# A change to a kernel

A Trainium2 kernel in Tile for eight cores. Each change is traced through the code before it is run; then its result is given, and at the end why.

## The inputs

From the reference program:

~~~python
kernel_name = 'mk_sandwich_d1_jaxref_r4_604cac'
~~~

The reference program's inputs, by name, type and shape, before any split over the cores:

~~~text
L0_attn_x: bfloat16 [8, 512, 256]
L0_attn_log_A_real: bfloat16 [256, 64]
L0_attn_A_imag: bfloat16 [256, 64]
L0_attn_C_re: bfloat16 [256, 64]
L0_attn_C_im: bfloat16 [256, 64]
L0_attn_log_dt: bfloat16 [256]
L0_attn_D: bfloat16 [256]
L0_attn_ln_w: bfloat16 [256]
L0_attn_ln_b: bfloat16 [256]
L0_ffn_ln_g: bfloat16 [256]
L0_ffn_ln_b: bfloat16 [256]
L0_ffn_rW: bfloat16 [256, 8]
L0_ffn_rb: bfloat16 [8]
L0_ffn_W1: bfloat16 [8, 256, 512]
L0_ffn_b1: bfloat16 [8, 512]
L0_ffn_W2: bfloat16 [8, 512, 256]
L0_ffn_b2: bfloat16 [8, 256]
~~~

## The kernel

This version passes the check below.

~~~python
import contextlib
import numpy as np
import ml_dtypes
from concourse import bass, mybir
F32 = mybir.dt.float32
BF16 = mybir.dt.bfloat16
ALU = mybir.AluOpType
ACT = mybir.ActivationFunctionType
GROUPS = [list(range(8))]
CORES = ("core_a", "core_b", "hbm")
EPS = 1e-5
TWO_PI = 2.0 * np.pi
MAGIC = float(1.5 * 2**23)
def input_shard_spec():
    h = (CORES, None)
    return {
        "L0_attn_x": (CORES, None, None),
        "L0_attn_log_A_real": h,
        "L0_attn_A_imag": h,
        "L0_attn_C_re": h,
        "L0_attn_C_im": h,
        "L0_attn_log_dt": (CORES,),
        "L0_attn_D": (CORES,),
    }
def _bf(a):
    return np.ascontiguousarray(a).astype(ml_dtypes.bfloat16)
def _fwd(pos):
    f = np.arange(128)[None, :].astype(np.float64)
    re = np.cos(TWO_PI * f * pos / 256)
    im = -np.sin(TWO_PI * f * pos / 256)
    im[:, 0] = np.cos(np.pi * pos[:, 0])
    return np.concatenate([re, im], axis=1)
def _c0():
    c = np.zeros((128, 84))
    c[:32, 0:32] = np.eye(32)
    c[:, 32:48] = 32.0 * np.arange(16)
    c[:, 48] = 1.0
    c[:, 49:81] = np.arange(32)
    return _bf(c)
def _cdft():
    m = np.arange(128)[:, None].astype(np.float64)
    f = m
    mt = m.T
    g1 = 2 * np.cos(TWO_PI * f * mt / 256) / 256
    g1[0] = 1.0 / 256
    g2 = -g1
    g2[0] = np.cos(np.pi * mt[0]) / 256
    g3 = -2 * np.sin(TWO_PI * f * mt / 256) / 256
    g3[0] = 0
    return _bf(np.concatenate([_fwd(m), g1, g2, g3, np.eye(128)], axis=1))
def _cph():
    b = np.arange(32)[:, None].astype(np.float64)
    c = np.zeros((64, 4, 256))
    for o in range(4):
        c[:32, o] = _fwd(128.0 + 32 * o + b)
        c[32:, o] = _fwd(32.0 * o + b)
    return _bf(c.reshape(64, 1024))
def kernel(tc, ins, outs):
    nc = tc.nc
    V, S, G, T = nc.vector, nc.scalar, nc.gpsimd, nc.tensor
    I = {k.replace("L0_attn_", "a_").replace("L0_ffn_", "f_"): v for k, v in ins.items()}
    out = outs[0]
    c0_d = nc.inline_tensor(_c0(), name="c0t")
    cd_d = nc.inline_tensor(_cdft(), name="cdft")
    cp_d = nc.inline_tensor(_cph(), name="cph")
    with (
        tc.sbuf_pool(name="sb", bufs=1) as sb,
        tc.sbuf_pool(name="wk", bufs=2) as wk,
        tc.psum_pool(name="psA", bufs=3) as psA,
        tc.psum_pool(name="psB", bufs=2) as psB,
        tc.psum_pool(name="psC", bufs=2) as psC,
        tc.psum_pool(name="psY", bufs=1) as psY,
    ):
        def pa(shape, dt=F32, name="pa"):
            return psA.tile(shape, dt, name=name, tag="A")
        def pb(shape, dt=F32, name="pb"):
            return psB.tile(shape, dt, name=name, tag="B")
        def py(shape, dt=F32, name="py"):
            return psY.tile(shape, dt, name=name, tag="Y")
        def pc(shape, dt=F32, name="pc"):
            return psC.tile(shape, dt, name=name, tag="C")
        def st(shape, dt=F32, name="t"):
            return sb.tile(shape, dt, name=name, tag=name)
        prm = [st([32, 64], BF16, f"prm{i}") for i in range(4)]
        c0 = st([128, 84], BF16, "c0")
        ldt = st([128, 16], BF16, "ldt")
        x = st([128, 4, 256], BF16, "x")
        dd = st([64, 32], BF16, "dd")
        cd = st([128, 768], BF16, "cd")
        cp = st([64, 4, 256], BF16, "cp")
        nc.gpsimd.dma_start(
            out=ldt[:], in_=I["a_log_dt"][:].rearrange("(g d) -> g d", g=2).unsqueeze(1).to_broadcast([2, 64, 16])
        )
        nc.sync.dma_start(out=prm[0][:], in_=I["a_log_A_real"][:, :])
        nc.scalar.dma_start(out=c0[:], in_=c0_d[:, :])
        nc.sync.dma_start(out=prm[1][:], in_=I["a_A_imag"][:, :])
        nc.sync.dma_start(out=prm[2][:], in_=I["a_C_re"][:, :])
        nc.sync.dma_start(out=prm[3][:], in_=I["a_C_im"][:, :])
        nc.gpsimd.dma_start(out=x[:], in_=I["a_x"][0].rearrange("(c p) h -> p c h", p=128))
        nc.sync.dma_start(out=cd[:], in_=cd_d[:, :])
        nc.sync.dma_start(out=cp[:], in_=cp_d[:, :].rearrange("p (o f) -> p o f", o=4))
        nc.sync.dma_start(out=dd[32:33, :], in_=I["a_D"][:].unsqueeze(0))
        lnw = st([128, 256], BF16, "lnw")
        lnb = st([128, 256], BF16, "lnb")
        nc.sync.dma_start(out=lnw[:], in_=I["a_ln_w"][:].partition_broadcast(128))
        nc.sync.dma_start(out=lnb[:], in_=I["a_ln_b"][:].partition_broadcast(128))
        bt = st([36, 128], BF16, "bt")
        nc.sync.dma_start(out=bt[0:32, :], in_=I["f_b1"][:, :].rearrange("e (j p) -> (e j) p", p=128))
        nc.sync.dma_start(out=bt[32:34, :], in_=I["f_ln_g"][:].rearrange("(k p) -> k p", p=128))
        nc.sync.dma_start(out=bt[34:36, :], in_=I["f_ln_b"][:].rearrange("(k p) -> k p", p=128))
        b2 = st([8, 256], BF16, "b2")
        nc.sync.dma_start(out=b2[:], in_=I["f_b2"][:, :])
        rw = st([128, 2, 8], BF16, "rw")
        nc.sync.dma_start(out=rw[:], in_=I["f_rW"][:, :].rearrange("(k p) e -> p k e", p=128))
        rb = st([128, 8], BF16, "rb")
        nc.sync.dma_start(out=rb[:], in_=I["f_rb"][:].partition_broadcast(128))
        w = st([128, 8, 2048], BF16, "w")
        w1 = w[:, :, 0:1024].rearrange("p e (k f) -> p e k f", k=2)
        w2 = w[:, :, 1024:2048].rearrange("p e (j h) -> p e j h", j=4)
        first = 3
        def weights(lo, hi):
            for e in range(lo, hi):
                nc.sync.dma_start(out=w1[:, e], in_=I["f_W1"][e].rearrange("(k p) f -> p k f", p=128))
                nc.sync.dma_start(out=w2[:, e], in_=I["f_W2"][e].rearrange("(j p) h -> p j h", p=128))
        weights(0, first)
        id32 = c0[0:32, 0:32]
        fa = cd[:, 0:256]
        g1, g2, g3, ident = (cd[:, 256 + 128 * i : 384 + 128 * i] for i in range(4))
        halfpi = st([128, 1], name="halfpi")
        V.memset(halfpi[:], TWO_PI / 4)
        mhalf = st([128, 4], name="mhalf")
        V.memset(mhalf[:], -0.5)
        dum = st([128, 4], name="dum")
        order = contextlib.ExitStack()
        ET = mybir.EngineType
        pool_order = contextlib.ExitStack()
        pool_order.enter_context(tc.manual_schedule(engines={ET.Pool}))
        order.enter_context(tc.manual_schedule(engines={ET.DVE, ET.Activation}))
        S.activation(dum[:, 0:1], halfpi[:], ACT.Exp)
        def warm(k, after=None):
            with tc.issue_after(after.ins) if after is not None else contextlib.nullcontext():
                p = pa([128, 256], name="warm")
                for _ in range(k):
                    mm = T.matmul(p[:], lhsT=cd[:, 0:128], rhs=cd[:, 0:256], start=True, stop=True)
            return mm
        last_inv = [None]
        def stats(src, name, n):
            mv = st([128, n, 2], name=name + "mv")
            for i in range(n):
                s6 = wk.tile([128, 6], F32, name=name + "s6", tag="s6", bufs=8)
                V.bn_stats(s6[:], src(i))
                V.bn_aggr(mv[:, i, :], s6[:])
            return mv
        last_pow = [None]
        def rsq(mv, name, n, scale=1.0, eps=EPS):
            r = st([128, n], name=name + "r")
            ve = st([128, n], name=name + "ve")
            V.tensor_scalar(ve[:], mv[:, :, 1], scale, eps, ALU.mult, ALU.add)
            last_pow[0] = G.tensor_tensor(r[:], ve[:], mhalf[:, 0:n], ALU.pow)
            return r
        pT = pc([128, 4, 16], name="pT")
        pT2 = pc([128, 4, 16], name="pT2")
        for i in range(4):
            for g in range(2):
                T.matmul(
                    (pT if i < 2 else pT2)[64 * g : 64 * g + 64, i, :],
                    lhsT=prm[i][:],
                    rhs=id32[:, 16 * g : 16 * g + 16],
                    start=True,
                    stop=True,
                )
        dt = st([128, 16], name="dt")
        S.activation(dt[:], ldt[:], ACT.Exp)
        ea = st([128, 16], name="ea")
        S.activation(ea[:], pT[:, 0, :], ACT.Exp)
        u = st([128, 16], name="u")
        V.scalar_tensor_tensor(u[:], pT[:, 1, :], 1.0 / TWO_PI, dt[:], ALU.mult, ALU.mult)
        dre = st([128, 16], name="dre")
        V.scalar_tensor_tensor(dre[:], ea[:], -1.0, dt[:], ALU.mult, ALU.mult)
        warm(34)
        lo, hi = slice(0, 17), slice(17, 49)
        def outer(eng, dst, src, part):
            n = part.stop - part.start
            eng.tensor_tensor(
                dst[:, :, part],
                src[:].unsqueeze(2).to_broadcast([128, 16, n]),
                c0[:, 32 + part.start : 32 + part.stop].unsqueeze(1).to_broadcast([128, 16, n]),
                ALU.mult,
            )
        t = st([128, 16, 49], name="tph")
        ra = st([128, 16, 49], name="ra")
        E = st([128, 16, 49], name="E")
        rr = st([128, 16, 49], name="rr")
        f = st([128, 16, 49], name="f")
        af = st([128, 16, 49], name="af")
        cs = st([128, 2, 16, 49], name="cs")
        outer(G, ra, dre, hi)
        outer(V, ra, dre, lo)
        c4 = st([128, 3, 16], name="c4")
        S.copy(c4[:, 0, :], pT[:, 1, :])
        S.copy(c4[:, 1:3, :], pT2[:, 2:4, :])
        aimc, cr, ci = (c4[:, i, :] for i in range(3))
        S.activation(E[:, :, lo], ra[:, :, lo], ACT.Exp)
        S.activation(E[:, :, hi], ra[:, :, hi], ACT.Exp)
        for part in (lo, hi):
            outer(V, t, u, part)
        for part in (lo, hi):
            V.tensor_scalar(rr[:, :, part], t[:, :, part], MAGIC, None, ALU.add)
        for part in (lo, hi):
            V.scalar_tensor_tensor(f[:, :, part], rr[:, :, part], MAGIC, t[:, :, part], ALU.subtract, ALU.subtract)
        a2 = st([128, 2, 16], name="a2")
        G.tensor_tensor(a2[:, 0, :], ea[:], ea[:], ALU.mult)
        G.tensor_tensor(a2[:, 1, :], aimc, aimc, ALU.mult)
        den = st([128, 16], name="den")
        G.tensor_tensor(den[:], a2[:, 0, :], a2[:, 1, :], ALU.add)
        inv = st([128, 16], name="inv")
        V.reciprocal(inv[:], den[:])
        q = st([128, 4, 16], name="q")
        G.tensor_tensor(q[:, 0, :], ci, aimc, ALU.mult)
        G.tensor_tensor(q[:, 1, :], cr, ea[:], ALU.mult)
        G.tensor_tensor(q[:, 2, :], ci, ea[:], ALU.mult)
        G.tensor_tensor(q[:, 3, :], cr, aimc, ALU.mult)
        qq = st([128, 2, 16], name="qq")
        G.tensor_tensor(qq[:, 0, :], q[:, 0, :], q[:, 1, :], ALU.subtract)
        G.tensor_tensor(qq[:, 1, :], q[:, 2, :], q[:, 3, :], ALU.add)
        qri = st([128, 2, 16], name="qri")
        G.tensor_tensor(qri[:], qq[:], inv[:].unsqueeze(1).to_broadcast([128, 2, 16]), ALU.mult)
        for part in (lo, hi):
            V.scalar_tensor_tensor(af[:, :, part], f[:, :, part], -1.0, f[:, :, part], ALU.mult, ALU.max)
        turn = -TWO_PI * (1 - 1e-6)
        for part in (lo, hi):
            S.activation(cs[:, 1, :, part], f[:, :, part], ACT.Sin, scale=turn)
            S.activation(cs[:, 0, :, part], af[:, :, part], ACT.Sin, bias=halfpi[:], scale=turn)
        S.activation(dum[:, 2:3], cs[:, 0, 0, 48:49], ACT.Gelu)
        mv1 = st([128, 4, 2], name="mv1")
        def xstats(cs_):
            for c in cs_:
                s6 = wk.tile([128, 6], F32, name="s6", tag="s6", bufs=8)
                V.bn_stats(s6[:], x[:, c, :])
                V.bn_aggr(mv1[:, c, :], s6[:])
        ecs = st([128, 2, 16, 17], name="ecs")
        R = st([128, 2, 16, 2, 32], BF16, "R")
        for c in (1, 0):
            V.tensor_tensor(ecs[:, c], cs[:, c, :, lo], E[:, :, lo], ALU.mult)
        G.tensor_tensor(R[:, 1, :, 0], cs[:, 1, :, hi], E[:, :, hi], ALU.mult)
        S.copy(R[:, 1, :, 1], R[:, 1, :, 0])
        G.tensor_tensor(R[:, 0, 0:10, 0], cs[:, 0, 0:10, hi], E[:, 0:10, hi], ALU.mult)
        nr = ecs[:, 0, :, 16:17].rearrange("p h o -> p o h").to_broadcast([128, 2, 16])
        ni = ecs[:, 1, :, 16:17].rearrange("p h o -> p o h").to_broadcast([128, 2, 16])
        al = st([128, 2, 2, 16], name="al")
        V.tensor_tensor(al[:, 1], ni, qri[:], ALU.mult)
        V.scalar_tensor_tensor(al[:, 0], nr, 1.0, qri[:], ALU.subtract, ALU.mult)
        V.tensor_scalar(al[:], al[:], 2.0, None, ALU.mult)
        ab = st([128, 2, 16], name="ab")
        V.tensor_tensor(ab[:, 0, :], al[:, 0, 0, :], al[:, 1, 1, :], ALU.add)
        V.tensor_tensor(ab[:, 1, :], al[:, 1, 0, :], al[:, 0, 1, :], ALU.subtract)
        V.tensor_tensor(R[:, 0, 10:16, 0], cs[:, 0, 10:16, hi], E[:, 10:16, hi], ALU.mult)
        S.copy(R[:, 0, :, 1], R[:, 0, :, 0])
        m1 = st([128, 2, 16, 16], name="m1")
        m2 = st([128, 2, 16, 16], name="m2")
        for i, m in enumerate((m1, m2)):
            V.tensor_tensor(
                m[:], ecs[:, :, :, 0:16], ab[:, i, :].unsqueeze(1).unsqueeze(3).to_broadcast([128, 2, 16, 16]), ALU.mult
            )
        L = st([128, 2, 16, 16], BF16, "L")
        V.tensor_tensor(L[:, 0], m1[:, 0], m2[:, 1], ALU.subtract)
        V.scalar_tensor_tensor(L[:, 1], m1[:, 1], -1.0, m2[:, 0], ALU.mult, ALU.subtract)
        dd1 = st([64, 32], BF16, "dd1")
        G.tensor_scalar(dd1[32:33, :], dd[32:33, :], 1.0, None, ALU.add)
        kb = st([64, 16, 32], BF16, "kb")
        G.memset(kb[0:32, 0:4, :], 0.0)
        x1 = st([128, 4, 256], BF16, "x1")
        def xnorm(cs_):
            for c in cs_:
                V.tensor_scalar(
                    x1[:, c, :], x[:, c, :], mv1[:, c, 0:1], r1[c // 2][:, c % 2 : c % 2 + 1], ALU.subtract, ALU.mult
                )
        pk = [pc([64, 16, 16], name=f"pk{g}") for g in range(2)]
        for h in range(16):
            for g in range(2):
                rows = slice(64 * g, 64 * g + 64)
                for c in range(2):
                    mm = T.matmul(
                        pk[g][:, h, :],
                        lhsT=R[rows, c, h].rearrange("p g b -> p (g b)"),
                        rhs=L[rows, c, h, :],
                        start=(c == 0),
                        stop=(c == 1),
                    )
                    last_inv[0] = mm
        warm(7, last_inv[0])
        r1 = {}
        def r1s(half):
            cs_ = slice(2 * half, 2 * half + 2)
            r1[half] = rsq(mv1[:, cs_], f"n1{half}", 2)
        xstats((0, 1))
        r1s(0)
        for g in range(2):
            hs = slice(16 * g, 16 * g + 16)
            V.tensor_copy(kb[0:32, 4:16, hs], pk[g][0:32, :, 0:12].rearrange("p h a -> p a h"))
            hs = slice(16 - 16 * g, 32 - 16 * g)
            S.copy(kb[32:64, :, hs], pk[1 - g][32:64].rearrange("p h a -> p a h"))
        pf = [pc([128, 128], name=f"pf{c}") for c in range(2)]
        for c in range(2):
            for o in range(4):
                T.matmul(
                    pf[c][:],
                    lhsT=cp[:, o, c * 128 : c * 128 + 128],
                    rhs=kb[:, o : o + 13 : 4, :],
                    start=(o == 0),
                    stop=False,
                    skip_group_check=True,
                )
            T.matmul(
                pf[c][:, 0:32],
                lhsT=cp[32:33, 0, c * 128 : c * 128 + 128],
                rhs=dd1[32:33, :],
                start=False,
                stop=True,
                skip_group_check=True,
            )
        xf = st([128, 3, 4, 256], BF16, "xf")
        def spectrum(half):
            hs = slice(2 * half, 2 * half + 2)
            for c in range(2):
                p = pc([128, 2, 256], name="pxf")
                last_inv[0] = T.matmul(p[:], lhsT=fa[:, c * 128 : c * 128 + 128], rhs=x1[:, hs, :], start=True, stop=True)
                S.copy(xf[:, c, hs, :], p[:])
            G.tensor_copy(xf[:, 2, hs, :], xf[:, 0, hs, :])
        ks = st([128, 2, 128], BF16, "ks")
        xnorm((0, 1))
        V.tensor_copy(ks[:, 0], pf[0][:])
        S.copy(ks[:, 1], pf[1][:])
        xstats((2, 3))
        vx = st([128, 4], name="vx")
        V.tensor_scalar(vx[:], mv1[:, :, 1], 1.0 + EPS, EPS * EPS, ALU.mult, ALU.add)
        kall = st([128, 8, 256], BF16, "kall")
        with tc.collective(replica_groups=GROUPS, shared_outs=[kall[:]], sems=1) as cc:
            (recv,) = cc.sems
            inc = cc.remote_dma_broadcast_einops(
                kall[:], ks[:].rearrange("p c n -> p (c n)"), remote_sem=recv, repeat="R p f -> S p R f"
            )
            cc.wait_inc(recv, inc, acquire=[kall[:]])
        spectrum(0)
        warm(12, last_inv[0])
        r1s(1)
        xnorm((2, 3))
        S.copy(w[0:1, first:8, 0:2048:1024], kall[0:1, 0 : 8 - first, 0:2])
        weights(first, 8)
        pbt = pa([128, 36], name="pbt")
        T.matmul(pbt[:], lhsT=bt[:], rhs=ident[0:36, 0:36], start=True, stop=True)
        cols = st([128, 36], name="cols")
        S.copy(cols[:], pbt[:])
        kv = kall[:].rearrange("p r (c d h) -> p c d r h", c=2, d=4)
        x2 = st([128, 4, 256], F32, "x2")
        acc = st([128, 4, 256], F32, "acc")
        inverse = ((g1, g2), (g3, g3))
        def conv(c0_, n, bank=py):
            ybox = []
            def yt():
                if not ybox:
                    ybox.append(bank([128, n, 256], name="y"))
                return ybox[0]
            last = c0_ + n - 1
            steps, psteps = [], []
            def products(d, w, c, pr, lo, k):
                (G if d >= 2 else V).tensor_tensor(
                    pr[:, c].rearrange("p n (r h) -> p n r h", r=8),
                    xf[:, w + c, lo : lo + k, :].rearrange("p n (r h) -> p n r h", r=8),
                    kv[:, c, d].unsqueeze(1).to_broadcast([128, k, 8, 32]),
                    ALU.mult,
                )
            def pair(d, w, pr, lo):
                (G if d >= 2 else V).tensor_tensor(
                    pr[:, :, 0].rearrange("p c (r h) -> p c r h", r=8),
                    xf[:, w : w + 2, lo, :].rearrange("p c (r h) -> p c r h", r=8),
                    kv[:, :, d],
                    ALU.mult,
                )
            def invert(d, w, c, pr, k):
                last_inv[0] = T.matmul(
                    yt()[:, n - k : n, :],
                    lhsT=inverse[w][c],
                    rhs=pr[:, c],
                    start=(d == 0 and w == 0 and c == 0),
                    stop=(d == last and w == 1 and c == 1),
                    skip_group_check=True,
                )
            def step(d, w, c, box):
                put = deferred.append if d >= 2 else lambda f: f()
                lo = max(c0_ - d, 0)
                k = last - d - lo + 1
                if c == 0:
                    box.append(wk.tile([128, 2, k, 256], BF16, name="pr", tag=f"pr{k}{d >= 2}", bufs=6))
                pr = box[0]
                if k == 1:
                    if c == 0:
                        pair(d, w, pr, lo)
                        for c_ in range(2):
                            put(lambda c_=c_: invert(d, w, c_, pr, k))
                else:
                    products(d, w, c, pr, lo, k)
                    put(lambda: invert(d, w, c, pr, k))
            for d in range(last + 1):
                k = last - d - max(c0_ - d, 0) + 1
                for w in range(2):
                    box = []
                    for c in range(2 if k > 1 else 1):
                        (psteps if d >= 2 else steps).append(lambda d=d, w=w, c=c, box=box: step(d, w, c, box))
            return yt, steps, psteps
        pending = []
        later, starts, weights_of = {}, {}, {}
        ppending, deferred = [], []
        def pfill(k):
            for _ in range(min(k, len(ppending))):
                ppending.pop(0)()
        def fill(k):
            for _ in range(min(k, len(pending))):
                pending.pop(0)()
        def chain(c0_, n, yt, nm, zT, z_lo=0):
            def moments(src, what):
                mv = st([128, n, 2], name=nm + what + "mv")
                s6 = [wk.tile([128, 6], F32, name=nm + "s6", tag="s6", bufs=8) for _ in range(n)]
                for i in range(n):
                    V.bn_stats(s6[i][:], src(i))
                yield
                for i in range(n):
                    V.bn_aggr(mv[:, i, :], s6[i][:])
                yield
                return mv
            y = yt()
            mv2 = yield from moments(lambda i: y[:, i, :], "n2")
            r2 = rsq(mv2, nm + "n2", n)
            yield
            tt = st([128, n, 256], F32, nm + "tt")
            for i in range(n):
                V.scalar_tensor_tensor(tt[:, i, :], y[:, i, :], mv2[:, i, 0:1], lnw[:], ALU.subtract, ALU.mult)
            yield
            for i in range(n):
                V.scalar_tensor_tensor(tt[:, i, :], tt[:, i, :], r2[:, i : i + 1], lnb[:], ALU.mult, ALU.add)
            yield
            mv3 = yield from moments(lambda i: tt[:, i, :], "n3")
            r3 = rsq(mv3, nm + "n3", n)
            v3 = st([128, n], name=nm + "v3")
            V.tensor_scalar(v3[:], mv3[:, :, 1], 1.0 + EPS, None, ALU.mult)
            yield
            cov = st([128, n], name=nm + "cov")
            c2 = st([128, n], name=nm + "c2")
            for i in range(n):
                junk = wk.tile([128, 256], BF16, name="junk", tag="junk", bufs=2)
                V.scalar_tensor_tensor(
                    junk[:],
                    x[:, c0_ + i, :],
                    mv1[:, c0_ + i, 0:1],
                    tt[:, i, :],
                    ALU.subtract,
                    ALU.mult,
                    accum_out=cov[:, i : i + 1],
                )
            yield
            V.tensor_scalar(c2[:], cov[:], 2.0 * (1.0 + EPS) / 256, None, ALU.mult)
            yield
            ve4 = st([128, n], name=nm + "ve4")
            for i in range(n):
                ri, k = r3[:, i : i + 1], slice(i, i + 1)
                V.scalar_tensor_tensor(v3[:, k], v3[:, k], ri, c2[:, k], ALU.mult, ALU.add)
            yield
            for i in range(n):
                ri, k = r3[:, i : i + 1], slice(i, i + 1)
                V.scalar_tensor_tensor(ve4[:, k], v3[:, k], ri, vx[:, c0_ + i : c0_ + i + 1], ALU.mult, ALU.add)
            r4b = st([128, n], name=nm + "r4b")
            G.tensor_tensor(r4b[:], ve4[:], mhalf[:, 0:n], ALU.pow)
            yield
            xs = st([128, n, 256], F32, nm + "xs")
            m4 = st([128, n], name=nm + "m4")
            for i in range(n):
                ri = r3[:, i : i + 1]
                V.scalar_tensor_tensor(xs[:, i, :], tt[:, i, :], ri, x[:, c0_ + i, :], ALU.mult, ALU.add)
            yield
            for i in range(n):
                ri = r3[:, i : i + 1]
                V.scalar_tensor_tensor(
                    m4[:, i : i + 1], mv3[:, i, 0:1], ri, mv1[:, c0_ + i, 0:1], ALU.mult, ALU.add
                )
            yield
            z0 = st([128, n, 256], BF16, nm + "z0")
            for i in range(n):
                V.tensor_scalar(z0[:, i, :], xs[:, i, :], m4[:, i : i + 1], r4b[:, i : i + 1], ALU.subtract, ALU.mult)
            for k in range(2):
                pz = pc([128, n * 128], BF16, name="pz")
                for i in range(n):
                    T.transpose(pz[:, i * 128 : i * 128 + 128], z0[:, i, k * 128 : k * 128 + 128], ident)
                S.activation(
                    zT[:, k, z_lo : z_lo + n * 128],
                    pz[:],
                    ACT.Identity,
                    bias=cols[:, 34 + k : 35 + k],
                    scale=cols[:, 32 + k : 33 + k],
                )
            yield
            v4 = st([128, n], name=nm + "v4")
            V.tensor_scalar(v4[:], ve4[:], 1.0 / (1.0 + EPS), EPS - EPS * EPS / (1.0 + EPS), ALU.mult, ALU.add)
            r4 = st([128, n], name=nm + "r4")
            G.tensor_tensor(r4[:], v4[:], mhalf[:, 0:n], ALU.pow)
            def start(eng=G):
                for i in range(n):
                    eng.tensor_scalar(
                        acc[:, c0_ + i, :], xs[:, i, :], m4[:, i : i + 1], r4[:, i : i + 1], ALU.subtract, ALU.mult
                    )
            def residual():
                c3 = st([128, n], name=nm + "c3")
                G.tensor_tensor(c3[:], mv3[:, :, 0], r3[:], ALU.mult)
                for i in range(n):
                    G.tensor_scalar(x2[:, c0_ + i, :], xs[:, i, :], c3[:, i : i + 1], None, ALU.subtract)
            later[nm] = residual
            starts[nm] = start
            yield
        def router(c0_, n, zT, z_lo, nm):
            pl = pc([128, n, 8], name="pl")
            for i in range(n):
                for k in range(2):
                    T.matmul(
                        pl[:, i, :],
                        lhsT=zT[:, k, z_lo + i * 128 : z_lo + i * 128 + 128],
                        rhs=rw[:, k, :],
                        start=(k == 0),
                        stop=(k == 1),
                    )
            sp = [128, n, 8]
            lg = st(sp, name=nm + "lg")
            V.tensor_tensor(lg[:], pl[:], rb[:].unsqueeze(1).to_broadcast(sp), ALU.add)
            yield
            mx = st(sp, name=nm + "mx")
            for i in range(n):
                V.max(mx[:, i, :], lg[:, i, :])
            yield
            sh = st(sp, name=nm + "sh")
            V.tensor_tensor(sh[:], lg[:], mx[:, :, 0:1].to_broadcast(sp), ALU.subtract)
            th = st(sp, name=nm + "th")
            S.activation(th[:], sh[:], ACT.Tanh, scale=0.5)
            yield
            om = st(sp, name=nm + "om")
            V.tensor_scalar(om[:], th[:], -1.0, 1.0, ALU.mult, ALU.add)
            yield
            V.reciprocal(om[:], om[:])
            yield
            ex = st(sp, name=nm + "ex")
            em = st(sp, name=nm + "em")
            Z = st([128, n], name=nm + "Z")
            s2 = st([128, n], name=nm + "s2")
            for i in range(n):
                V.scalar_tensor_tensor(ex[:, i], th[:, i], 1.0, om[:, i], ALU.add, ALU.mult, accum_out=Z[:, i : i + 1])
            yield
            for i in range(n):
                V.scalar_tensor_tensor(
                    em[:, i], lg[:, i], mx[:, i, 1:2], ex[:, i], ALU.is_ge, ALU.mult, accum_out=s2[:, i : i + 1]
                )
            yield
            dn = st([128, n], name=nm + "dn")
            V.scalar_tensor_tensor(dn[:], Z[:], 1e-8, s2[:], ALU.mult, ALU.max)
            yield
            V.reciprocal(dn[:], dn[:])
            yield
            wt = st(sp, name=nm + "wt")
            V.tensor_tensor(wt[:], em[:], dn[:].unsqueeze(2).to_broadcast(sp), ALU.mult)
            weights_of[nm] = wt
            yield
        def turned(n, wt, nm):
            wtb = st([128, n, 8], BF16, nm + "wtb")
            V.tensor_copy(wtb[:], wt[:])
            pw = pc([8, n * 128], BF16, name="pw")
            for i in range(n):
                T.transpose(pw[:, i * 128 : i * 128 + 128], wtb[:, i, :], ident)
            wT = st([8, n * 128], BF16, nm + "wT")
            V.tensor_copy(wT[:], pw[:])
            return wT
        def bias2(c0_, n, wT):
            for k in range(c0_, c0_ + n):
                if f"p{k}" in later:
                    later[f"p{k}"]()
            pq = pc([128, n, 256], name="pq")
            for i in range(n):
                T.matmul(pq[:, i, :], lhsT=wT[:, i * 128 : i * 128 + 128], rhs=b2[:], start=True, stop=True)
            hs = slice(c0_, c0_ + n)
            V.tensor_tensor(acc[:, hs, :], acc[:, hs, :], pq[:], ALU.add)
        wb = st([128, 8, 128], BF16, "wb")
        def spread(wT):
            for lo, hi in ((0, 4), (4, 8)):
                p = pc([128, hi - lo, 128], name="pwb")
                for e in range(lo, hi):
                    T.matmul(
                        p[:, e - lo, :], lhsT=id32[0:8, e : e + 1].to_broadcast([8, 128]), rhs=wT, start=True, stop=True
                    )
                V.tensor_copy(wb[:, lo:hi, :], p[:])
        def scale(e, hid, eng=G):
            h = wk.tile([128, 4, 128], BF16, name="hidw", tag="hidw", bufs=8)
            eng.tensor_tensor(h[:], hid[:, :, 128:256], wb[:, e, :].unsqueeze(1).to_broadcast([128, 4, 128]), ALU.mult)
            return h
        hi3 = st([128, 256], BF16, "hi3")
        def base():
            G.tensor_copy(hi3[:], acc[:, 3, :])
        last_hidden = [None]
        def hidden(e, zT, lo=0, hi=256, hid=None):
            if hid is None:
                hid = wk.tile([128, 4, 256], BF16, name="hid", tag="hid", bufs=8)
            for j in range(4):
                ph = pa([128, 256], name="ph")[:, 0 : hi - lo]
                for k in range(2):
                    last_hidden[0] = T.matmul(
                        ph, lhsT=w1[:, e, k, j * 128 : j * 128 + 128], rhs=zT[:, k, lo:hi], start=(k == 0), stop=(k == 1)
                    )
                S.activation(hid[:, j, lo:hi], ph, ACT.Gelu, bias=cols[:, e * 4 + j : e * 4 + j + 1])
            return hid
        def hidden1(e, zT, lo, hid=None):
            if hid is None:
                hid = wk.tile([128, 4, 256], BF16, name="hid", tag="hid", bufs=8)
            ph = pa([128, 4, 128], name="ph1")
            T.matmul(
                ph[:],
                lhsT=bt[0:32, :],
                rhs=id32[:, 4 * e : 4 * e + 4].unsqueeze(2).to_broadcast([32, 4, 128]),
                start=True,
                stop=False,
                skip_group_check=True,
            )
            for j in range(4):
                for k in range(2):
                    last_hidden[0] = T.matmul(
                        ph[:, j],
                        lhsT=w1[:, e, k, j * 128 : j * 128 + 128],
                        rhs=zT[:, k, lo : lo + 128],
                        start=False,
                        stop=(k == 1),
                        skip_group_check=True,
                    )
            S.activation(hid[:, :, lo : lo + 128], ph[:], ACT.Gelu)
            return hid
        def project(c0_, i, e, hid, wt, late=False, turns=None):
            bank = pa if late else pb
            if turns is not None:
                bank = (pb, pb, py)[turns[0] % 3]
                turns[0] += 1
            po = bank([128, 256], name="po")
            for j in range(4):
                mm = T.matmul(po[:], lhsT=hid[:, j, i * 128 : i * 128 + 128], rhs=w2[:, e, j, :], start=(j == 0), stop=(j == 3))
            we = wt[:, i, e : e + 1]
            a = acc[:, c0_ + i, :]
            V.scalar_tensor_tensor(a, po[:], we, a, ALU.mult, ALU.add)
            return mm
        ov = out[:, :, :].rearrange("b (c p) h -> p b c h", p=128)
        epst = st([128, 1], name="epst")
        V.memset(epst[:], EPS)
        every = [st([128, 8, n * 256], BF16, f"every{i}") for i, n in enumerate((2, 1, 1))]
        parts = ((slice(0, 128),), (slice(0, 64), slice(64, 128)), [slice(32 * k, 32 * k + 32) for k in range(4)])
        def finish(i, c0_, n):
            nm = f"c{c0_}"
            if i < 2:
                mv5 = stats(lambda k: acc[:, c0_ + k, :], nm + "n5", n)
            else:
                mv5 = st([128, 1, 2], name="mv5")
                s65 = st([128, 2, 6], name="s65")
                for h in range(2):
                    V.bn_stats(s65[:, h, :], last[h][:])
                V.bn_aggr(mv5[:, 0, :], s65[:].rearrange("p h s -> p (h s)"))
            if i == 2:
                sd = st([128, 1], name="sd")
                S.activation(sd[:], mv5[:, 0, 1:2], ACT.Sqrt, bias=epst[:])
                r5 = st([128, 1], name="r5")
            else:
                r5 = rsq(mv5, nm + "n5", n)
            for k in range(n):
                a = acc[:, c0_ + k, :]
                for src, half in ((a, slice(0, 256)),) if i < 2 else zip(last, spans):
                    V.tensor_scalar(acc[:, c0_ + k, half], src[:], mv5[:, k, 0:1], None, ALU.subtract)
            if i == 2:
                V.reciprocal(r5[:], sd[:])
            yield
            fin = st([128, n, 256], BF16, nm + "fin")
            for k in range(n):
                c = c0_ + k
                V.scalar_tensor_tensor(fin[:, k], acc[:, c, :], r5[:, k : k + 1], x2[:, c, :], ALU.mult, ALU.add)
            ev = every[i]
            first_sem = sum(len(p) for p in parts[:i])
            sems = cc.sems[first_sem : first_sem + len(parts[i])]
            incs = [
                cc.remote_dma_broadcast_einops(
                    ev[rows], fin[rows].rearrange("p c h -> p (c h)"), remote_sem=recv, repeat="R p f -> S p R f"
                )
                for rows, recv in zip(parts[i], sems)
            ]
            for rows, recv, inc, queue in zip(parts[i], sems, incs, (nc.sync, nc.scalar if i == 2 else nc.sync) * 2):
                cc.wait_inc(recv, inc, acquire=[ev[rows]])
                evv = ev[rows].rearrange("p b (c h) -> p b c h", c=n)
                for k in range(n):
                    queue.dma_start(out=ov[rows, :, c0_ + k], in_=evv[:, :, k])
            yield
        zA = st([128, 2, 256], BF16, "zA")
        zB = st([128, 2, 256], BF16, "zB")
        y, steps, _ = conv(0, 1)
        for f_ in steps:
            f_()
        spectrum(1)
        y1, steps1, _ = conv(1, 1, pb)
        y2, steps, ppending = conv(2, 2)
        chains = {"a": chain(0, 1, y, "p0", zA), "b": chain(1, 1, y1, "p1", zA, 128)}
        def interleave(turns):
            for turn in turns:
                if turn in chains:
                    next(chains[turn], None)
                elif turn == "c":
                    steps1.pop(0)()
                elif turn == "y":
                    steps.pop(0)()
                elif turn == "p":
                    ppending.pop(0)()
                elif turn == "r":
                    next(route)
                elif turn == "0":
                    starts["p0"](V)
                else:
                    warm(18, last_inv[0])
        route = router(0, 1, zA, 0, "r0")
        interleave("ccaaapacacwaaaababaabpaaabbbbrbbrbrbbbbapprrbryryr0yryrb")
        starts["p1"](V)
        interleave("p" * len(ppending))
        order.close()
        cc = order.enter_context(
            tc.collective(replica_groups=GROUPS, shared_outs=[ev[:] for ev in every], sems=7)
        )
        wt0 = weights_of["r0"]
        hids = [hidden(e, zA, 0, 128) for e in range(3)]
        for _ in router(1, 1, zA, 128, "r1"):
            pass
        wt1 = weights_of["r1"]
        early = 3
        for e in range(early):
            project(0, 0, e, hids[e], wt0)
        for e in range(early):
            hidden(e, zA, 128, 256, hids[e])
        interleave("y" * len(steps))
        def both(e):
            project(0, 0, e, hids[e], wt0, turns=three)
            project(1, 0, e, hids[e][:, :, 128:256], wt1, turns=three)
        three = [0]
        for e in range(early):
            project(1, 0, e, hids[e][:, :, 128:256], wt1)
        with tc.issue_after(last_hidden[0].ins):
            for f_ in deferred:
                f_()
        for _ in chain(2, 2, y2, "p2", zB):
            pass
        starts["p2"]()
        for e in range(early, 8):
            hids.append(hidden(e, zA))
            both(e)
        bias2(0, 1, turned(1, wt0, "r0"))
        bias2(1, 1, turned(1, wt1, "r1"))
        for _ in router(2, 2, zB, 0, "r2"):
            pass
        wt1 = weights_of["r2"]
        spans = (slice(0, 192), slice(192, 256))
        last = []
        def gather_experts(h, es):
            half = spans[h]
            if es is None:
                last.append((py, pc)[h]([128, half.stop - half.start], name=f"last{h}"))
                T.matmul(last[h][:], lhsT=ident, rhs=hi3[:, half], start=True, stop=False, skip_group_check=True)
                T.matmul(last[h][:], lhsT=w3, rhs=b2[:, half], start=False, stop=False, skip_group_check=True)
                return
            for e in range(*es):
                for j in range(4):
                    T.matmul(
                        last[h][:],
                        lhsT=scaled[e][:, j, :],
                        rhs=w2[:, e, j, half],
                        start=False,
                        stop=(e == 7 and j == 3),
                        skip_group_check=True,
                    )
        with tc.manual_schedule(engines={ET.DVE}):
            wT = turned(2, wt1, "r2")
            w3 = wT[:, 128:256]
            fin0 = finish(0, 0, 2)
            next(fin0)
            hids = [hidden(0, zB)]
            project(2, 0, 0, hids[0], wt1, turns=three)
            spread(w3)
            base()
            next(fin0)
            scaled = {}
            on_dve = (1, 3, 6, 7)
            for e in range(1, 8):
                split = e >= 6
                if e - 1 not in on_dve:
                    scaled[e - 1] = scale(e - 1, hids[e - 1])
                hids.append(hidden(e, zB, 0, 128) if split else hidden(e, zB))
                project(2, 0, e, hids[e], wt1, turns=three if e < 5 else None)
                if e in on_dve and not split:
                    scaled[e] = scale(e, hids[e], V)
                if e == 4:
                    bias2(2, 1, wT)
            fin2 = finish(1, 2, 1)
            next(fin2)
            for h in range(2):
                gather_experts(h, None)
                gather_experts(h, (0, 6))
            for e in range(6, 8):
                hidden(e, zB, 128, 256, hids[e])
            scaled[6] = scale(6, hids[6], V)
            next(fin2)
            scaled[7] = scale(7, hids[7], V)
            for h in range(2):
                gather_experts(h, (6, 8))
            S.activation(dum[:, 3:4], hids[7][:, 3, 255:256], ACT.Sqrt, scale=0.0, bias=epst[:])
            for _ in finish(2, 3, 1):
                pass
        order.close()
        pool_order.close()
~~~

## The check

Each version is built for the chip and then run in the instruction-level simulator with its race detector on. The run must end, and the outputs must be finite and agree with the reference within bounds. A version can fail by a data race, a semaphore race, a deadlock, NaN or inf, wrong values, a read of memory that it has not written, or a refusal by the build. The simulator fills memory that was never written with NaN and refuses most reads of bytes that still belong to an earlier tile. Tile gives a tile its slot at its first write; tiles of one tag take their slots in the order in which the code first writes them, while other ready work may be reordered; a deadlock over slots is found when the kernel is built. The race detector takes semaphore waits and drains, with what follows from them, as order. Queue order serves between TensorE's matmuls and transposes, except in the row-tile case below; on another engine it does not order a compute instruction's write after an earlier compute instruction's read, whatever the distance. It also counts as data races, when nothing orders them, two engines on one PSUM bank and 32-partition quadrant, reads included; two matmuls from different row tiles of one tiling mode into one bank and quadrant; and two Pool instructions in which different Q7 cores both read or both write the same 16 partitions, the cores being counted from each operand's start partition. A wait on an engine's compute instruction covers its earlier compute instructions. Most reads of SBUF or PSUM bytes last written under another tensor's name are refused, padding included.

## Change 1, to the kernel above

~~~diff
--- before.py
+++ after.py
@@ -571,27 +571,28 @@
             pw = pc([8, n * 128], BF16, name="pw")
             for i in range(n):
                 T.transpose(pw[:, i * 128 : i * 128 + 128], wtb[:, i, :], ident)
+                yield
             wT = st([8, n * 128], BF16, nm + "wT")
             V.tensor_copy(wT[:], pw[:])
-            return wT
-        def bias2(c0_, n, wT):
-            for k in range(c0_, c0_ + n):
-                if f"p{k}" in later:
-                    later[f"p{k}"]()
+            turned_of[nm] = wT
+        turned_of = {}
+        def bias2(c0_, n, nm):
+            wT = turned_of[nm]
             pq = pc([128, n, 256], name="pq")
             for i in range(n):
                 T.matmul(pq[:, i, :], lhsT=wT[:, i * 128 : i * 128 + 128], rhs=b2[:], start=True, stop=True)
+                yield
             hs = slice(c0_, c0_ + n)
             V.tensor_tensor(acc[:, hs, :], acc[:, hs, :], pq[:], ALU.add)
         wb = st([128, 8, 128], BF16, "wb")
-        def spread(wT):
-            for lo, hi in ((0, 4), (4, 8)):
-                p = pc([128, hi - lo, 128], name="pwb")
-                for e in range(lo, hi):
-                    T.matmul(
-                        p[:, e - lo, :], lhsT=id32[0:8, e : e + 1].to_broadcast([8, 128]), rhs=wT, start=True, stop=True
-                    )
-                V.tensor_copy(wb[:, lo:hi, :], p[:])
+        def spread(lo, hi):
+            w3 = turned_of["r2"][:, 128:256]
+            p = pc([128, hi - lo, 128], name="pwb")
+            for e in range(lo, hi):
+                T.matmul(p[:, e - lo, :], lhsT=id32[0:8, e : e + 1].to_broadcast([8, 128]), rhs=w3, start=True, stop=True)
+                if e % 2:
+                    yield
+            V.tensor_copy(wb[:, lo:hi, :], p[:])
         def scale(e, hid, eng=G):
             h = wk.tile([128, 4, 128], BF16, name="hidw", tag="hidw", bufs=8)
             eng.tensor_tensor(h[:], hid[:, :, 128:256], wb[:, e, :].unsqueeze(1).to_broadcast([128, 4, 128]), ALU.mult)
@@ -753,64 +754,91 @@
         for e in range(early, 8):
             hids.append(hidden(e, zA))
             both(e)
-        bias2(0, 1, turned(1, wt0, "r0"))
-        bias2(1, 1, turned(1, wt1, "r1"))
+        for k, wt in ((0, wt0), (1, wt1)):
+            if f"p{k}" in later:
+                later[f"p{k}"]()
+            for _ in turned(1, wt, f"r{k}"):
+                pass
+            for _ in bias2(k, 1, f"r{k}"):
+                pass
         for _ in router(2, 2, zB, 0, "r2"):
             pass
         wt1 = weights_of["r2"]
         spans = (slice(0, 192), slice(192, 256))
         last = []
-        def gather_experts(h, es):
-            half = spans[h]
-            if es is None:
-                last.append((py, pc)[h]([128, half.stop - half.start], name=f"last{h}"))
-                T.matmul(last[h][:], lhsT=ident, rhs=hi3[:, half], start=True, stop=False, skip_group_check=True)
-                T.matmul(last[h][:], lhsT=w3, rhs=b2[:, half], start=False, stop=False, skip_group_check=True)
-                return
-            for e in range(*es):
-                for j in range(4):
+        def part(e):
+            for j in range(4 if e is not None else 2):
+                for h, half in enumerate(spans):
+                    if e is None and j == 0:
+                        last.append(pc([128, half.stop - half.start], name=f"last{h}"))
+                    if e is None:
+                        lhs, rhs = (ident, hi3[:, half]) if j == 0 else (turned_of["r2"][:, 128:256], b2[:, half])
+                    else:
+                        lhs, rhs = scaled[e][:, j, :], w2[:, e, j, half]
                     T.matmul(
-                        last[h][:],
-                        lhsT=scaled[e][:, j, :],
-                        rhs=w2[:, e, j, half],
-                        start=False,
-                        stop=(e == 7 and j == 3),
-                        skip_group_check=True,
+                        last[h][:], lhsT=lhs, rhs=rhs, start=(e is None and j == 0), stop=(e == 7 and j == 3), skip_group_check=True
                     )
-        with tc.manual_schedule(engines={ET.DVE}):
-            wT = turned(2, wt1, "r2")
-            w3 = wT[:, 128:256]
-            fin0 = finish(0, 0, 2)
-            next(fin0)
-            hids = [hidden(0, zB)]
-            project(2, 0, 0, hids[0], wt1, turns=three)
-            spread(w3)
-            base()
-            next(fin0)
-            scaled = {}
+                yield
+        def projected(e):
+            po = (pb, pb, py)[three[0] % 3]([128, 256], name="po")
+            three[0] += 1
+            for j in range(4):
+                T.matmul(po[:], lhsT=hids[e][:, j, 0:128], rhs=w2[:, e, j, :], start=(j == 0), stop=(j == 3))
+                yield
+            a = acc[:, 2, :]
+            V.scalar_tensor_tensor(a, po[:], wt1[:, 0, e : e + 1], a, ALU.mult, ALU.add)
+        def now(f):
+            f()
+            return
+            yield
+        def scaling(e):
+            def f():
+                scaled[e] = scale(e, hids[e], V if e in on_dve else G)
+            return f
+        with tc.manual_schedule(engines={ET.DVE, ET.PE}):
+            hids, scaled = [], {}
             on_dve = (1, 3, 6, 7)
-            for e in range(1, 8):
-                split = e >= 6
-                if e - 1 not in on_dve:
-                    scaled[e - 1] = scale(e - 1, hids[e - 1])
-                hids.append(hidden(e, zB, 0, 128) if split else hidden(e, zB))
-                project(2, 0, e, hids[e], wt1, turns=three if e < 5 else None)
-                if e in on_dve and not split:
-                    scaled[e] = scale(e, hids[e], V)
-                if e == 4:
-                    bias2(2, 1, wT)
-            fin2 = finish(1, 2, 1)
-            next(fin2)
-            for h in range(2):
-                gather_experts(h, None)
-                gather_experts(h, (0, 6))
-            for e in range(6, 8):
-                hidden(e, zB, 128, 256, hids[e])
-            scaled[6] = scale(6, hids[6], V)
-            next(fin2)
-            scaled[7] = scale(7, hids[7], V)
-            for h in range(2):
-                gather_experts(h, (6, 8))
+            fin0, fin2 = finish(0, 0, 2), finish(1, 2, 1)
+            calls = {"A": fin0, "B": fin0, "C": fin2, "D": fin2}
+            def work(plan):
+                for c, k in zip(plan[0::2], plan[1::2]):
+                    if c == "p":
+                        yield from projected(int(k))
+                    elif c == "s":
+                        yield from part(int(k))
+                    elif c == "h":
+                        yield from part(None)
+                    elif c == "m":
+                        yield from now(scaling(int(k)))
+                    elif c == "t":
+                        yield from turned(2, wt1, "r2")
+                    elif c == "w":
+                        yield from spread(4 * int(k), 4 * int(k) + 4)
+                    elif c == "b":
+                        yield from bias2(2, 1, "r2")
+                    elif c == "r":
+                        yield from now(later["p2"])
+                    elif c == "i":
+                        yield from now(base)
+                    else:
+                        yield from now(lambda: next(calls[c]))
+            todo = work("A0t0p0w0w1B0r0i0p1m0m1h0p2m2s0p3m3p4b0m4s1p5m5p6s2p7C0s3s4s5m6D0m7s6s7")
+            def block(e, j, lo, hi):
+                ph = pa([128, 256], name="ph")[:, 0 : hi - lo]
+                for k in range(2):
+                    T.matmul(ph, lhsT=w1[:, e, k, j * 128 : j * 128 + 128], rhs=zB[:, k, lo:hi], start=(k == 0), stop=(k == 1))
+                S.activation(hids[e][:, j, lo:hi], ph, ACT.Gelu, bias=cols[:, e * 4 + j : e * 4 + j + 1])
+            quota = "0000221222122212221222121111111111111112"
+            spots = [(e, j, 0, 256) for e in range(6) for j in range(4)]
+            spots += [(e, j, lo, lo + 128) for lo in (0, 128) for e in (6, 7) for j in range(4)]
+            for (e, j, lo, hi), count in zip(spots, quota):
+                if j == 0 and lo == 0:
+                    hids.append(wk.tile([128, 4, 256], BF16, name="hid", tag="hid", bufs=8))
+                block(e, j, lo, hi)
+                for _ in range(int(count)):
+                    next(todo, None)
+            for _ in todo:
+                pass
             S.activation(dum[:, 3:4], hids[7][:, 3, 255:256], ACT.Sqrt, scale=0.0, bias=epst[:])
             for _ in finish(2, 3, 1):
                 pass
~~~

### Trace

1. The hunks in order.
 - `turned` becomes a generator that stores its result in `turned_of[nm]`. It still takes `pw` from `pc` (tag "C").
 - `bias2` becomes a generator that takes `nm`, and the `later` calls move out of it. It still takes `pq` from `pc`.
 - `spread(lo, hi)` becomes a generator covering one half per call, with `pwb` from `pc`.
 - The calls for blocks 0 and 1 are rewritten as loops that exhaust the generators.
 - `gather_experts` is replaced by `part(e)`. `last0` moves from `py` to `pc`, and `last1` stays in `pc`.
 - `projected` takes its bank from `(pb, pb, py)`. `now` and `scaling` are new helpers.
 - The manual schedule now covers `ET.PE` as well as `ET.DVE`. A plan string `todo` is interleaved with `block` calls (bank `pa`) according to `quota`.

2. The early loops. `for _ in turned(1, wt, f"r{k}")` runs the generator to its end, so `turned_of["r0"]` and `turned_of["r1"]` are set before `bias2(k, 1, ...)` reads them. `later["p0"]` and `later["p1"]` are filled near the end of `chain`, and the `if ... in later` guard is kept. `turned_of = {}` is executed when the function definitions run, before any generator body. These calls behave as before.

3. Does the quota match the spots? The spots number 6*4 = 24 plus 2*2*4 = 16, which is 40. The string is `0000`, five times `2212`, then fifteen `1`s and a `2`, which is 40 digits. They sum to 35 + 17 = 52 calls of `next`. The yields in `todo` are t 2, eight projections 32, w 4, h 2, eight `part(e)` 32 and b 1, or 73. The final `for _ in todo` runs the rest. `now` yields nothing, so its work runs on the way to the next yield.

4. Are hidden tiles read before they are written?
 - `p0` starts after 2 yields, inside block (1, 1), when all four blocks of expert 0 are written.
 - `p1` starts at call 11; the blocks of experts 0 and 1 (8 spots, 7 calls) are done.
 - `p2` starts at call 17, and after 12 spots only 14 calls have been spent.
 - `p4` starts at call 29, and 20 spots consume 28 calls, so expert 4 is complete.
 - `p6` starts at call 42. The first 24 spots spend 35 calls, so this is the seventh spot after them, (7, 2, 0, 128), with the low half of expert 6 written.
 - `p7` starts at call 50, in the upper-half spots, after the low half of expert 7.
 - `m6` follows 65 yields, beyond 52, so it runs in the final drain, after every upper half. `m7` is later still.
 
 The list append happens on `j == 0 and lo == 0`, which gives eight tiles in expert order. This suspicion closes on the counts.

5. Are the scaled tiles and the base copy available? `m0` to `m5` precede `s0` to `s5` in the plan, and `s6` and `s7` follow `m6` and `m7`. `i0` (`base`) precedes `h0`, which reads `hi3`. `w0w1` precede `m0`, which reads `wb`. `r0` fills `x2` for blocks 2 and 3, and it precedes `D0` and the last `finish`, which read it. `wt1[:, 0, ...]` and `acc[:, 2, :]` match the old `project(2, 0, ...)`. The lambda `next(calls[c])` is called at once inside `now`, so the late binding of `c` is harmless.

6. The accumulation of `last0` and `last1`: each has its own "C" slot, and PSUM slots are padded to a bank, so the `start=True` of one does not clear the bits of the other, whose zero region, the Trainium skill's PSUM page states, is one 2 KiB bank. The second matmul of `part(None)` has K = 8 and the others K = 128. All are on the one engine and all start at partition 0. No fault here.

7. Bank counts: A 3, B 2, C 2, Y 1, eight in all. No pool, tag or larger slot is added, so there is no space refusal from this.

8. The users of tag "C", in plan order `A0t0p0w0w1B0r0i0p1m0m1h0p2m2s0p3m3p4b0m4s1...`:
 - `t0`: `pw`, released after `V.tensor_copy(wT[:], pw[:])`.
 - `w0`, `w1`: two `pwb` tiles, each released after its `V.tensor_copy(wb...)`.
 - `h0`: `last0` and `last1`, both written in the j = 0 trip of `part(None)`.
 - `b0`: `pq = pc([128, n, 256], name="pq")`.
 
 `psC` is declared with `bufs=2`. After `h0` both slots belong to `last0` and `last1`. Question: is either given back before `pq` is first written?

9. After `h0`, the accessors of `last0` and `last1` are the matmuls of `part(0)` to `part(7)` and then the reads in `finish(2, 3, 1)`, namely `V.bn_stats(s65[:, h, :], last[h][:])` and the `tensor_scalar` over `zip(last, spans)`. A tile is released only after all of its accessors. In the plan, `s1` to `s7` come after `b0`, and the last `finish` comes after the whole plan.

10. Could another order of execution rescue it? `pq` needs a slot that only the later matmuls and DVE reads free. PE is now under `tc.manual_schedule(engines={ET.DVE, ET.PE})`, so the `pq` matmul stands before `s1` in PE order, and `s1` cannot be issued before it. The DVE order gives the same cycle on its own: `V.tensor_tensor(acc[:, hs, :], acc[:, hs, :], pq[:], ALU.add)` precedes the `bn_stats` of `last` in DVE order, and it waits for `pq`. First writes within a tag also go in code order, so `pq` cannot be placed ahead of `last0`.

11. Why the earlier version escaped this: `last0` was in `py` and `last1` in `pc`, and `bias2(2, 1, wT)` ran at e == 4, before `gather_experts(h, None)` wrote either. Here both halves move into the two-slot tag, and `b0` also falls after `h0`. The cycle is in the printed lines.

12. Remaining places: `projected` rotates `pb, pb, py` for all eight experts; `py` is no longer held by `last0`, so those slots turn over through the `scalar_tensor_tensor` reads. The three "A" slots turn over through the GELU activations. Neither adds a second cycle.

13. Weighing: the only fault found is the slot cycle of tag "C", where `pq` waits for `last0` or `last1`, whose last accessors stand behind `pq` in both PE and DVE order. It holds on every schedule and would be met while the kernel is built, before any race or value could be examined. The forecast is a deadlock over slots.

Verdict before the run: it deadlocks (chance of passing: 3 in 100).

### Result

The version deadlocked.

~~~text
concourse.bass_interp.DeadlockException: Deadlock detected!
Tile pq_1297 (needed by I-1298, InstMatmult from kernel.py::583) is waiting for a slot of tag 'C' of pool 'psC' (bufs=2); all of that tag's slots are held by last0_1219, last1_1221.
If the tiles on a line above must be live at the same time, raise bufs= for their tag or give some of them another tag.
Core 0, ins I-1300, InstMatmult from kernel.py::829 deadlocked waiting for instruction I-1298, InstMatmult from kernel.py::583 to start in instruction I-1300
Core 0, ins I-1301, InstMatmult from kernel.py::829 deadlocked waiting for instruction I-1300, InstMatmult from kernel.py::829 to start in instruction I-1301
Core 0, ins I-1302, InstActivation from kernel.py::830 deadlocked waiting for instruction I-1301, InstMatmult from kernel.py::829 to complete in instruction I-1302
Core 0, ins I-1303, InstTensorTensor from kernel.py::586 deadlocked waiting for instruction I-1298, InstMatmult from kernel.py::583 to complete in instruction I-1303
Core 0, ins I-1306, InstMatmult from kernel.py::778 deadlocked waiting for instruction I-1301, InstMatmult from kernel.py::829 to start in instruction I-1306
Core 0, ins I-1307, InstMatmult from kernel.py::778 deadlocked waiting for instruction I-1306, InstMatmult from kernel.py::778 to start in instruction I-1307
Core 0, ins I-1308, InstMatmult from kernel.py::778 deadlocked waiting for instruction I-1307, InstMatmult from kernel.py::778 to start in instruction I-1308
Core 0, ins I-1309, InstMatmult from kernel.py::778 deadlocked waiting for instruction I-1308, InstMatmult from /o
~~~

## Trying a fix

Steps 8 to 10 found this: `pq_1297` of the message is the tile of `b0`, and `last0_1219` and `last1_1221` hold both slots of tag 'C' from `h0` on. The repair must write and read `pq` before `h0`; moving `b0` there needs no other bank.

~~~diff
--- before.py
+++ after.py
@@ -823,5 +823,5 @@
                     else:
                         yield from now(lambda: next(calls[c]))
-            todo = work("A0t0p0w0w1B0r0i0p1m0m1h0p2m2s0p3m3p4b0m4s1p5m5p6s2p7C0s3s4s5m6D0m7s6s7")
+            todo = work("A0t0p0w0w1B0r0i0p1m0m1b0h0p2m2s0p3m3p4m4s1p5m5p6s2p7C0s3s4s5m6D0m7s6s7")
             def block(e, j, lo, hi):
                 ph = pa([128, 256], name="ph")[:, 0 : hi - lo]
~~~

`pq` is now written after both `pwb` tiles are copied out, and its `tensor_tensor` precedes `h0` in DVE order, so `last0` and `last1` find slots; nothing later takes tag "C". `t0` still precedes `b0`, and `C0` follows it. One yield moves forward, so `p2` to `p4` start one call later, on hidden blocks already written; `p5` onward keep their calls. The main risk is a race that the build failure hid. Chance of passing: 88 in 100.

The patched version passed the check.

The patched version passed, so no second fault stood behind the slots; it was not run on a chip. The patch cures the fault and drops no work of the change; it only moves `b0`. "must write and read `pq` before `h0`" is too strong: a bank of another tag for `pq` could also serve. "written after both `pwb` tiles are copied out" is not ensured: `pq` needs one free slot of the two. "precedes `h0` in DVE order" is also inexact: `h0` issues only matmuls. What counts is that the `tensor_tensor` that reads `pq` needs nothing of `last0` or `last1`, so `pq` can give back its slot before both of them are placed.

## Why change 1 failed

The rule is in the check's description, the message and the code: `psC` has two slots, first writes go in code order, and a tile keeps its slot until its last accessor, for `last` the reads in `finish(2, 3, 1)`. Before the change `bias2(2, 1, wT)` ran before `gather_experts(h, None)`, so `pq` never waited for `last`. Putting `b0` ahead of `h0` restores that order; it does not silence the check.

On a chip. The build stops while the instructions are being ordered, so no program exists and nothing reaches a chip.

The trace in hindsight. The forecast of a deadlock was right, for the right cause. Steps 8 to 10 decided it: the users of tag "C" in plan order, then the accessors that hold `last0` and `last1`. Step 11 is false in "both halves move into the two-slot tag": only `last0` moved; `last1` already came from `pc`, as step 1 says. The failing build did not reach the readiness checks of step 4. The patched version did, with `p2`, `p3` and `p4` each one call later, and it passed. No step rested on left-out lines.

To carry over. When an accumulator moves into a PSUM tag shared with short-lived tiles, or a plan string reorders work, list that tag's first writes in order and count the tiles alive at each against `bufs`, up to the accumulator's last reader.
